# A change to a kernel

A Trainium2 kernel in raw Bass. Each change is traced through the code before it is run; then its result is given, and at the end why.

## The inputs

From the reference program:

~~~python
kernel_name = 'mk_adaln_attn_ffn_d1_seqx_r8_23c13e'
~~~

The reference program's inputs, by name, type and shape:

~~~text
x: float32 [32, 32, 256]
cond_2048: float32 [32, 256]
L0_cond_ada_w: float32 [256, 1536]
L0_cond_ada_b: float32 [1536]
L0_cond_qkv_w: float32 [256, 6144]
L0_cond_qkv_b: float32 [6144]
L0_cond_out_w: float32 [2048, 256]
L0_cond_out_b: float32 [256]
L0_cond_ffn_w1: float32 [256, 1024]
L0_cond_ffn_b1: float32 [1024]
L0_cond_ffn_w2: float32 [1024, 256]
L0_cond_ffn_b2: float32 [256]
L0_attn_Wz: float32 [256, 256]
L0_attn_bz: float32 [256]
L0_attn_Wn: float32 [256, 256]
L0_attn_bn: float32 [256]
L0_cond2_coupling: float32 [256, 256]
L0_cond2_bias: float32 [256]
L0_ffn_Wr: float32 [16, 256]
L0_ffn_br: float32 [16]
L0_ffn_W1: float32 [1024, 256]
L0_ffn_W2: float32 [256, 1024]
~~~

## The kernel

This version passes the check below. Parts that the changes do not touch are left out, as marked.

~~~python
from contextlib import ExitStack
import concourse.bass as bass
from concourse import mybir
ALU = mybir.AluOpType
ACT = mybir.ActivationFunctionType
F32 = mybir.dt.float32
F16 = mybir.dt.float16
BF16 = mybir.dt.bfloat16
AX_X = mybir.AxisListType.X
P = 128
B, T, D = 32, 32, 256
N = B * T
KB = D // P
H, DH = 16, 128
QUAD = 4
NQUAD = H // QUAD
HALF = N // 2
NH = N // HALF
G = N // P
NB4 = P // T
MLP = 4 * D
MB = MLP // P
NBLK, TOPK = 16, 4
LN_EPS = 1e-6
# ... lines 25 to 47 left out
SHIFT1, SCALE1, GATE1, SHIFT2, SCALE2, GATE2 = range(6)
NBANK = 5
# ... lines 50 to 52 left out
USE_OUT = [[28, 29, 32, 37], [33, 34, 38, 39]]
USES_PER_PASS = 40
CSCALE = 64.0
# ... lines 56 to 62 stand in the diff
        def sem(name):
            return ctx.enter_context(nc.semaphore(name))
        bank = [ctx.enter_context(nc.psum_tensor(f"bank{i}", [P, 512], F32)) for i in range(NBANK)]
        score = ctx.enter_context(nc.psum_tensor("score", [P, 2, 512], F32))
        spare = ctx.enter_context(nc.psum_tensor("spare", [P, 512], F32))
        x_sb = sb("x_sb", [P, KB, N])
        cond_sb = sb("cond_sb", [P, KB, B])
# ... lines 70 to 72 left out
        wqk_sb = sb("wqk_sb", [P, QUAD, KB, 2, DH])
        wv_sb = sb("wv_sb", [P, KB, QUAD * DH])
        wo_sb = sb("wo_sb", [P, QUAD, D])
# ... lines 76 to 80 left out
        coup_rest = sb("coup_rest", [P, KB, D])
# ... lines 82 to 85 left out
        ones = sb("ones", [P, P])
        ident = sb("ident", [P, P], BF16)
        ident32 = sb("ident32", [P, P])
        ada = sb("ada", [P, 6, KB, B])
# ... lines 90 to 96 stand in the diff
        x1 = sb("x1", [P, KB, N])
        big = sb("big", [P, 2 * 4096])
# ... lines 99 to 107 stand in the diff
        tok_rstd = sb("tok_rstd", [P, G])
        tok_tmp = sb("tok_tmp", [P, G])
        ao_pair = ao_sb[:].rearrange("p j n -> p (j n)").bitcast(F16).rearrange("p (j c n) -> p j c n", j=QUAD, c=2)
        x1_pair = x1[:].rearrange("p k n -> p (k n)").bitcast(F16).rearrange("p (c k n) -> p c k n", c=2, k=KB)
# ... lines 112 to 114 left out
        wo_pair = pairs_sb[:, 4096:6144].rearrange("p (c j n) -> p c j n", c=2, j=QUAD)
# ... lines 116 to 119 left out
        sc = sb("sc", [P, G, T])
        pe_ = sb("pe_", [P, G, T])
        pn = sb("pn", [P, G, T])
# ... lines 123 to 130 stand in the diff
        tz = sb("tz", [P, HALF])
        tz_of = (tz[:], var[:, 0])
# ... lines 133 to 138 stand in the diff
        zb = square[:, 1]
        f1_pair = wqk_sb[:].rearrange("p j k w d -> p (j k w d)").bitcast(F16).rearrange("p (c n) -> p c n", c=2)
        f2_parts = (wv_sb[:].rearrange("p k n -> p (k n)").bitcast(F16), wo_sb[:].rearrange("p j n -> p (j n)").bitcast(F16))
        w1_pair = f2_sb[:].rearrange("p m n -> p (m n)").bitcast(F16).rearrange("p (c n) -> p c n", c=2)
        w2_pair = f1_sb[:].rearrange("p k n -> p (k n)").bitcast(F16).rearrange("p (c n) -> p c n", c=2)
        h_half = big[:, 0:MB * P].rearrange("p (a n) -> p a n", a=2)
# ... lines 145 to 153 stand in the diff
        qs = sb("qs", [P, 3, KB, B])
        ps = sb("ps", [P, KB * B])
# ... lines 156 to 161 left out
        sq = sb("sq", [P, KB * B])
# ... lines 163 to 175 left out
        def v_(name, j=None):
            a, b = VEC[name]
            return vec[:, a:b] if j is None else vec[:, a + j:a + j + 1]
# ... lines 179 to 181 left out
        ada2_summed = sem("ada2_summed")
        ada1_read = sem("ada1_read")
        ada2_ready = sem("ada2_ready")
        ident32_ready = sem("ident32_ready")
        tok_var_ready = sem("tok_var_ready")
        tok_std_ready = sem("tok_std_ready")
# ... lines 188 to 191 left out
        qk_loaded = [sem(f"qk_loaded{j}") for j in range(QUAD)]
        v_loaded = sem("v_loaded")
        o_loaded = sem("o_loaded")
# ... lines 195 to 205 stand in the diff
        act_step = sem("act_step")
        full = [sem(f"full{i}") for i in range(NBANK)]
        free = [sem(f"free{i}") for i in range(NBANK)]
# ... lines 209 to 216 left out
        high_placed = sem("high_placed")
        ptx_ready = sem("ptx_ready")
# ... lines 219 to 228 stand in the diff
        hid_high_ready = sem("hid_high_ready")
        hid_low_ready = sem("hid_low_ready")
        coup_ready = sem("coup_ready")
        x3_ready = sem("x3_ready")
# ... lines 233 to 256 left out
        coupled = sem("coupled")
        p_ready = sem("p_ready")
# ... lines 259 to 267 stand in the diff
        FILL = {0: W2[24:30], 1: [("logits", 0)], 2: [("logits", 1)], 3: W2[30:38], 4: HID[0:8], 5: HID[8:16],
                6: HID[16:24], 7: MASK[0:4] + W2[38:42], 8: W2[42:48] + HID[24:27], 9: HID[27:35], 10: HID[35:43],
# ... lines 270 to 272 left out
        def bank_of(use):
            return use % NBANK
        def count_of(use, start=0):
            return start * (USES_PER_PASS // NBANK) + use // NBANK + 1
        NPAR = USES_PER_PASS // NBANK
        NSPLIT = len(SPLIT_ORDER)
# ... lines 279 to 285 left out
        def mlp_arrays(t):
# ... lines 287 to 290 left out
            hi, lo = ((f1_pair[:, 0], f1_pair[:, 1]), f2_parts, (w2_pair[:, 0], w2_pair[:, 1]),
                      (w1_pair[:, 0], w1_pair[:, 1]))[f]
            return w, hi[:, s], lo[:, s]
        class Own:
            def __init__(self, eng, semaphore):
                self.eng, self.sem, self.n, self.base = eng, semaphore, 0, 0
            def step(self, ins):
                ins.then_inc(self.sem, 1)
# ... lines 299 to 306 stand in the diff
        def _(sp):
            for n in range(G // 2):
                sp.dma_start(x_tok[:, 2 * n:2 * n + 2], xtok[:, 2 * n:2 * n + 2]).then_inc(x_loaded[n], 16)
            sp.dma_start(wqk_sb[:, 0], wqk[0]).then_inc(qk_loaded[0], 16)
            sp.dma_start(wv_sb[:], wv[0]).then_inc(v_loaded, 16)
            sp.dma_start(adaw_sb[:, :, 2 * D:], ada_w[:, :, 2 * D:]).then_inc(ada2_loaded, 16)
# ... lines 313 to 336 stand in the diff
            sp.wait_ge(stored, 16 * G)
        @block.gpsimd
        def _(pool):
# ... lines 340 to 343 left out
            own.wait()
# ... lines 345 to 355 left out
            def mlp_split_low(t):
                w, high_part, low_part = mlp_arrays(t)
                pool.wait_ge(mlp_high_ready, t + 1)
                nc.gpsimd.tensor_scalar(w, w, WSCALE, None, ALU.mult).then_inc(mlp_scaled, 1)
                pool.wait_ge(mlp_scaled, t + 1)
                nc.gpsimd.tensor_tensor(low_part, w, high_part, ALU.subtract).then_inc(mlp_split, 1)
            for i in range(NQUAD):
# ... lines 363 to 370 stand in the diff
                        s = slice(q * T, (q + 1) * T)
                        pool.wait_ge(high_placed, i * (QUAD * NB4) + NB4 * j + q + 1)
                        nc.gpsimd.tensor_tensor(ptx[s, 1, :, s], pt[s], ptx[s, 0, :, s], ALU.subtract
                                                ).then_inc(ptx_ready, 1)
                for t in range(NSPLIT):
                    split(t)
                    if t == 3:
                        pool.wait_ge(split_ready, i * NSPLIT + t + 1)
                        place_low(0)
                        pool.wait_ge(ptx_ready, i * (QUAD * NB4) + NB4)
                pool.wait_ge(split_ready, i * NSPLIT + NSPLIT)
                for j in range(1, QUAD):
# ... lines 383 to 389 stand in the diff
                pool.wait_ge(ptx_ready, i * (QUAD * NB4) + QUAD * NB4)
            pool.wait_ge(x1_ready, 2 * NH)
# ... lines 392 to 395 left out
        def _(act):
            own = Own(act, act_step)
# ... lines 398 to 416 stand in the diff
                    s = slice(h * HALF, (h + 1) * HALF)
                    act.wait_ge(normed, n * KB + k + 1)
                    nc.scalar.activation(x1_pair[:, 0, k, s], drive[:, k, s], ACT.Copy).then_inc(x1_high_ready, 1)
            def weights_high(i, t):
                w, pair = split_arrays(*SPLIT_ORDER[t])
                kind, part = SPLIT_ORDER[t]
# ... lines 423 to 525 left out
            def empty(use, dst, func, bias=0.0, scale=1.0):
# ... lines 527 to 545 stand in the diff
                        act.wait_ge(hid_low_ready, n - 1)
                    use = USE_F1[h] + m
                    empty(use, gelu_of[n % 2], ACT.Gelu, bias=v_("ffn_b1", m), scale=1.0 / WSCALE)
                    act.wait_ge(free[bank_of(use)], count_of(use) + 1)
# ... lines 550 to 628 left out
        def _(pe):
            def mm(dst, lhsT, rhs, start, stop, **kw):
                return nc.tensor.matmul(dst, lhsT, rhs, start=start, stop=stop, **kw)
            def parts3(dst, a, b):
                return sum3(dst, ((a, b),))
            def sum3(dst, operands, start=True, stop=True):
                for n, (a, b) in enumerate(operands):
                    mm(dst, a[:, 0], b[:, 0], start and n == 0, False)
# ... lines 637 to 652 stand in the diff
                        last = mm(dst[:, (c - first) * B:(c - first + 1) * B], adaw_sb[:, k, c * P:(c + 1) * P], cond_sb[:, k],
                                  k == 0, k == KB - 1)
                return last
            pe.wait_ge(small_loaded, 48)
            ada_chunks(spare, 0, 2 * KB).then_inc(ada_summed, 1)
            pe.wait_ge(ident32_ready, 1)
            for g in range(G):
                pe.wait_ge(tok_normed, g + 1)
                for k in range(KB):
                    last = nc.tensor.transpose(bank[g // 4 * KB + k][:, g % 4 * P:(g % 4 + 1) * P],
                                               x_norm[:, g, k * P:(k + 1) * P], ident32[:])
                    if g % 4 == 3:
# ... lines 665 to 671 stand in the diff
                    return bank[bank_of(use)]
                def taken(use):
                    pe.wait_ge(free[bank_of(use)], i * NPAR + count_of(use) + 1)
                def project(j):
                    pe.wait_ge(split_ready, i * NSPLIT + SPLIT_ORDER.index(("qk", j)) + 1)
                    weights = wqk_pair[:, j % 2].rearrange("p c (k w d) -> p c k w d", k=KB, w=2)
                    for h in range(NH):
                        pe.wait_ge(x1_ready, h + 1)
# ... lines 680 to 701 left out
                def mix(j):
# ... lines 703 to 705 left out
                    pe.wait_ge(ptx_ready, i * (QUAD * NB4) + NB4 * (j + 1))
                    for h in range(NH):
# ... lines 708 to 711 left out
                                          ptx[:, :, g])
# ... lines 713 to 719 stand in the diff
                            taken(USE_PV[j])
                            taken(USE_PV[j] + 1)
# ... lines 722 to 729 stand in the diff
                values(0, 1)
# ... lines 731 to 753 left out
            def fill(use):
                pe.wait_ge(free[bank_of(use)], count_of(use))
                return bank[bank_of(use)]
            def product(use, weights, rhs, nk):
                dst = fill(use)
# ... lines 759 to 771 stand in the diff
                if h == 0:
                    pe.wait_ge(mlp_split, 4)
                weights = f1_pair.rearrange("p c (k n) -> p c k n", k=KB)
                for m in range(MB):
                    dst = fill(USE_F1[h] + m)
                    sum3(dst[:], [(weights[:, :, k, m * P:(m + 1) * P], x1_pair[:, :, k, h * HALF:(h + 1) * HALF])
                                  for k in range(KB)]).then_inc(full[bank_of(USE_F1[h] + m)], 1)
            def output_layer(h):
# ... lines 780 to 785 left out
                for m, ob in order:
                    pe.wait_ge(hid_low_ready, h * MB + m + 1)
                    s = slice(m * D + ob * P, m * D + (ob + 1) * P)
                    hi, lo = (hid_pair[:, m, c, h * HALF:(h + 1) * HALF] for c in range(2))
# ... lines 790 to 792 left out
                    if m == MB - 1:
                        last.then_inc(full[bank_of(USE_F2[h] + ob)], 1)
            def gates(h):
                pe.wait_ge(x3_ready, (h + 1) * KB)
# ... lines 797 to 804 stand in the diff
            output_layer(1)
# ... lines 806 to 811 left out
            def drop(m):
                last = mm(bank[m // 4][:, m % 4 * P:(m % 4 + 1) * P], dropx[:, m * P:(m + 1) * P], ident[:], False, True,
                          skip_group_check=True)
                if m % 4 == 3:
                    last.then_inc(hidden_full, 1)
            def second_layer(part):
                m, ob, c = part // 6, part % 6 // 3, part % 3
                at = m * D + ob * P
# ... lines 820 to 888 left out
        def _(dve):
            own = Own(dve, dve_step)
            V = nc.vector
            V.memset(sq[:, 0:1], 0.0).then_inc(free[NBANK - 1], 1)
            V.memset(eps[:], LN_EPS).then_inc(eps_ready, 1)
            own.step(V.memset(lg[:, NBLK:], BIG))
            def mod(c, k, h):
                nb = HALF // T
# ... lines 897 to 940 stand in the diff
            for g in range(G):
                if g == 0:
                    own.wait()
# ... lines 944 to 964 left out
            def add_ada(src, first, last):
                return V.tensor_tensor(
                    ada[:, first:last].rearrange("p a k b -> p (a k) b"),
                    src[:, first * KB * B:last * KB * B].rearrange("p (a b) -> p a b", b=B),
                    v_("ada_b")[:, first * KB:last * KB].unsqueeze(2).broadcast_to([P, (last - first) * KB, B]), ALU.add)
# ... lines 970 to 973 left out
            for h in range(NH):
# ... lines 975 to 979 left out
                for k in range(KB):
                    dve.wait_ge(free[h * KB + k], 1)
                    V.tensor_tensor(tok(drive[:, k, s]), tok(drive[:, k, s]), mod(SHIFT1, k, h), ALU.add
                                    ).then_inc(normed, 1)
                for k in range(KB):
                    dve.wait_ge(x1_high_ready, h * KB + k + 1)
                    last = V.tensor_tensor(x1_pair[:, 1, k, s], drive[:, k, s], x1_pair[:, 0, k, s], ALU.subtract)
                    if k < KB - 1:
                        own.step(last)
# ... lines 989 to 999 stand in the diff
            for i in range(NQUAD):
                own.n, own.base = 0, i * STEPS + start
                for w, name in enumerate(("q_b", "k_b", "v_b")):
                    V.tensor_scalar(pass_b[:, w], vec[:, i * QUAD + VEC[name][0]:(i + 1) * QUAD + VEC[name][0]], WSCALE, None,
                                    ALU.mult).then_inc(bias_ready, 1)
# ... lines 1005 to 1014 left out
                def low_proj(j, k):
                    h, w = k // 2, k % 2
                    hi, lo = (qk_sb[:, j % 2, w, c, h * HALF:(h + 1) * HALF] for c in range(2))
# ... lines 1018 to 1042 left out
                def low_pv(j):
                    for h in range(NH):
                        hi, lo = (ao_pair[:, j, c, h * HALF:(h + 1) * HALF] for c in range(2))
# ... lines 1046 to 1055 stand in the diff
                low_values(2)
                normalise(0)
# ... lines 1058 to 1071 left out
                add_heads(0, 0)
                normalise(3)
# ... lines 1074 to 1108 stand in the diff
                s = slice(h * HALF, (h + 1) * HALF)
                for ob in range(KB):
# ... lines 1111 to 1120 stand in the diff
                    n = h * KB + ob
                    use = USE_GRU[h] + 2 * ob
                    twice, four = npos[:], zb
                    dve.wait_ge(tn_ready, n + 1)
                    dve.wait_ge(free[bank_of(use)], count_of(use) + 1)
                    own.step(V.scalar_tensor_tensor(twice, nneg_of[n % 2], 1.0, nn_of[n % 2], ALU.add, ALU.add))
                    dve.wait_ge(free[bank_of(use + 1)], count_of(use + 1) + 1)
# ... lines 1128 to 1158 left out
            own.wait()
            own.step(V.tensor_copy(coup_parts[0][:], coup_rest[:]))
            own.wait()
            own.step(V.tensor_tensor(coup_parts[1][:], coup_rest[:], coup_parts[0][:], ALU.subtract))
            own.wait()
# ... lines 1164 to 1176 stand in the diff
            min_gru(0)
            residual(1)
            V.tensor_copy(qn[:], cond_sb[:]).then_inc(q_ready, 1)
# ... lines 1180 to 1330 left out
def kernel(**inputs):
# ... lines 1332 to 1340 left out
    arrays = {
        "xtok": a["x"].reshape(G, P, D).swapaxes(0, 1),
        "xT": rows(a["x"].transpose(2, 0, 1).reshape(D, N)),
        "condT": rows(a["cond_2048"].T),
        "ada_w": rows(a["L0_cond_ada_w"]),
# ... lines 1346 to 1351 stand in the diff
        "wo": a["L0_cond_out_w"].reshape(H, DH, D).transpose(1, 0, 2),
        "ffn_w1": rows(a["L0_cond_ffn_w1"]),
# ... lines 1354 to 1359 left out
        "w2T": rows(a["L0_ffn_W2"].T),
    }
# ... lines 1362 to 1367 stand in the diff
    got = r.results[0]["out_0_dram"].reshape(P, KB, T, B)
    return np.ascontiguousarray(got.transpose(3, 2, 1, 0).reshape(B, T, D))
~~~

## The check

Each version is built for the chip and then run in the instruction-level simulator with its race detector on. The run must end, and the outputs must be finite and agree with the reference within bounds. A version can fail by a data race, a semaphore race, a deadlock, NaN or inf, wrong values, a read of memory that it has not written, or a refusal by the build. The simulator fills memory that was never written with NaN and refuses most reads of bytes that still belong to an earlier tile.

## Change 1, to the kernel above

~~~diff
--- before.py
+++ after.py
@@ -56,7 +56,7 @@
 SPLIT_ORDER = [("qk", 0), ("v", 0), ("v", 1), ("qk", 1), ("qk", 2), ("o", 0), ("o", 1), ("qk", 3)]
 WSCALE = 16.0
 DROP = -2.0 ** 24
-def build(nc, xtok, xT, condT, ada_w, vecs, br, wqk, wv, wo, ffn_w1, ffn_w2, wzT, wnT, coupT, wrT, w1T, w2T, out):
+def build(nc, xtok, xT, condT, ada_w, vecs, gate_b, out_b, gate_rows, br, wqk, wv, wo, ffn_w1, ffn_w2, wzT, wnT, coupT, wrT, w1T, w2T, out):
     with ExitStack() as ctx:
         def sb(name, shape, dt=F32):
             return ctx.enter_context(nc.sbuf_tensor(name, shape, dt))
@@ -90,7 +90,6 @@
         centred = sb("centred", [P, KB, HALF])
         square = sb("square", [P, KB, HALF])
         var = sb("var", [P, NH, HALF])
-        newton = coup_rest[:].rearrange("p k n -> p (k n)")
         rstd = sb("rstd", [P, NH, HALF])
         eps = sb("eps", [P, 1])
         eps_log = sb("eps_log", [P, 1])
@@ -99,9 +98,19 @@
         qk_sb = big[:, 0:4096].bitcast(F16).rearrange("p (r w c n) -> p r w c n", r=2, w=2, c=2)
         v_sb = big[:, 4096:8192].bitcast(F16).rearrange("p (g c n) -> p g c n", g=G, c=2)
         adaw_sb = big[:, 4096:4096 + KB * 6 * D].rearrange("p (k n) -> p k n", k=KB)
+        drive = sb("drive", [P, KB, N])
+        drive_flat = drive[:].rearrange("p k n -> p (k n)")
         ao_sb = sb("ao_sb", [P, QUAD, N])
         x_tok = ao_sb[:, 0:2].rearrange("p j (g n) -> p (j g) n", n=D)
         x_norm = ao_sb[:, 2:4].rearrange("p j (g n) -> p (j g) n", n=D)
+        x2_norm = ao_sb[:, 0:2].rearrange("p j (g n) -> p (j g) n", n=D)
+        x3 = ao_sb[:, 2:4]
+        gate_tok = drive_flat.rearrange("p (g n) -> p g n", n=D)
+        gate_row = rstd[0:B, 0, 0:D]
+        gate_bias = rstd[0:B, 0, D:2 * D]
+        out_bias = rstd[:, 1, 0:D]
+        xtok_of = (centred[:].rearrange("p k (g n) -> p (k g) n", n=D), square[:].rearrange("p k (g n) -> p (k g) n", n=D))
+        tok_shift = sb("tok_shift", [P, G])
         tok_stats = sb("tok_stats", [P, G, 6])
         tok_mv = sb("tok_mv", [P, G, 2])
         tok_std = sb("tok_std", [P, G])
@@ -123,8 +132,9 @@
         pt = sb("pt", [P, G, T])
         sraw = sb("sraw", [P, G, T])
         ptx = sb("ptx", [P, 2, G, P], F16)
-        acc = sb("acc", [P, KB, N])
+        acc = sb("acc", [P, G, D])
         hb = sb("hb", [P, KB])
+        b2_scaled = sb("b2_scaled", [P, KB])
         bn_neg = sb("bn_neg", [P, KB])
         bn_twice = sb("bn_twice", [P, KB])
         nn_ = sb("nn_", [P, HALF])
@@ -133,6 +143,7 @@
         nn_of = (nn_[:], var[:, 1])
         wscale = tz
         tn = sb("tn", [P, HALF])
+        heads_of = (nn_[:], tn[:])
         nneg_of = (tn[:], square[:, 0])
         npos = sb("npos", [P, HALF])
         za = sb("za", [P, HALF])
@@ -145,9 +156,6 @@
         h_pair = big[:, MB * P:2 * MB * P].bitcast(F16).rearrange("p (c m n) -> p c m n", c=2, m=MB)
         hid_pair = big[:, :].bitcast(F16).rearrange("p (m c n) -> p m c n", m=MB, c=2)
         gelu_of = (npos[:], za[:])
-        centred_of = ((centred[:, 0], centred[:, 1]), (nn_[:], tn[:]))
-        square_of = ((square[:, 0], square[:, 1]), (npos[:], za[:]))
-        drive = sb("drive", [P, KB, N])
         drive_pair = sb("drive_pair", [P, 2, T, KB * B], F16)
         c2_shifted = sb("c2_shifted", [P, KB])
         scaled_eye = sb("scaled_eye", [P, P], F16)
@@ -195,11 +203,6 @@
         ones_ready = sem("ones_ready")
         ident_ready = sem("ident_ready")
         ada_summed = sem("ada_summed")
-        mean_ready = sem("mean_ready")
-        var_ready = sem("var_ready")
-        centred_ready = sem("centred_ready")
-        square_ready = sem("square_ready")
-        rstd_ready = sem("rstd_ready")
         x1_ready = sem("x1_ready")
         dve_step = sem("dve_step")
         pool_step = sem("pool_step")
@@ -219,10 +222,22 @@
         eps_ready = sem("eps_ready")
         normed = sem("normed")
         x1_high_ready = sem("x1_high_ready")
-        scaled_ready = sem("scaled_ready")
         w_high_ready = sem("w_high_ready")
         split_ready = sem("split_ready")
+        pool_scaled = sem("pool_scaled")
         x2_ready = sem("x2_ready")
+        xtok_loaded = sem("xtok_loaded")
+        bias_rows_loaded = sem("bias_rows_loaded")
+        gate_row_ready = sem("gate_row_ready")
+        gate_row_stored = sem("gate_row_stored")
+        gate_loaded = sem("gate_loaded")
+        heads_gated = sem("heads_gated")
+        ln_step = sem("ln_step")
+        tok_scale_ready = sem("tok_scale_ready")
+        x2_normed = sem("x2_normed")
+        x2_turned = sem("x2_turned")
+        turned_read = sem("turned_read")
+        residual_step = sem("residual_step")
         mlp_scaled = sem("mlp_scaled")
         mlp_high_ready = sem("mlp_high_ready")
         mlp_split = sem("mlp_split")
@@ -259,9 +274,10 @@
         out_ready = sem("out_ready")
         stored = sem("stored")
         AFTER = NQUAD * USES_PER_PASS
-        USE_F1 = [AFTER, AFTER + MB + KB]
-        USE_GRU = [AFTER + 2 * MB + KB, AFTER + 2 * (MB + KB) + 2 * KB]
-        USE_F2 = [AFTER + MB, AFTER + 2 * MB + KB + 2 * KB]
+        USE_X2 = [AFTER, AFTER + KB + MB]
+        USE_F1 = [AFTER + KB, AFTER + 3 * KB + MB]
+        USE_F2 = [AFTER + 2 * KB + MB, AFTER + 5 * KB + 2 * MB]
+        USE_GRU = [AFTER + 3 * KB + 2 * MB, AFTER + 6 * KB + 2 * MB]
         HID = [("hidden", part) for part in range(6 * MB)]
         MASK = [("mask", m) for m in range(MB)]
         W2 = [("out", part) for part in range(6 * MB)]
@@ -299,8 +315,6 @@
                 self.n += 1
             def wait(self):
                 self.eng.wait_ge(self.sem, self.base + self.n)
-        def var_bank(n):
-            return spare[:] if n % NH == 0 else score[:, 0]
         s8 = score[:].rearrange("p a (g s) -> p (a g) s", g=4)
         block = ctx.enter_context(nc.Block())
         @block.sync
@@ -313,24 +327,33 @@
             for j in range(1, QUAD):
                 sp.dma_start(wqk_sb[:, j], wqk[j]).then_inc(qk_loaded[j], 16)
             sp.dma_start(wo_sb[:], wo[:, 0:QUAD]).then_inc(o_loaded, 16)
+            for part in range(2):
+                sp.dma_start(xtok_of[part], xtok[:, part * G // 2:(part + 1) * G // 2]).then_inc(xtok_loaded, 16)
+            sp.dma_start(gate_bias, gate_b).then_inc(bias_rows_loaded, 16)
+            sp.dma_start(out_bias, out_b).then_inc(bias_rows_loaded, 16)
             sp.dma_start(x_sb[:], xT).then_inc(xT_loaded, 16)
             for dst, src in ((br_sb, br), (f1_sb, ffn_w1), (f2_sb, ffn_w2), (wz_sb, wzT), (wn_sb, wnT),
                              (coup_sb, coupT), (wr_sb, wrT), (w1_sb, w1T), (w2_sb, w2T)):
                 sp.dma_start(dst[:], src).then_inc(late_loaded, 16)
-            with sp.Fori(0, NQUAD - 1) as i:
+            for i in range(NQUAD - 1):
                 for t, (kind, part) in enumerate(SPLIT_ORDER):
                     if (kind, part) in (("v", 0), ("o", 0)):
                         continue
                     sp.wait_ge(split_ready, i * NSPLIT + t + 1)
                     if kind == "qk":
-                        sp.dma_start(wqk_sb[:, part],
-                                     wqk[bass.ds(i * QUAD + QUAD + part, 1)].rearrange("a p k w d -> (a p) k w d")
-                                     ).then_inc(qk_loaded[part], 16)
+                        sp.dma_start(wqk_sb[:, part], wqk[(i + 1) * QUAD + part]).then_inc(qk_loaded[part], 16)
                     elif kind == "v":
-                        sp.dma_start(wv_sb[:], wv[bass.ds(i + 1, 1)].rearrange("a p k n -> (a p) k n")
-                                     ).then_inc(v_loaded, 16)
+                        sp.dma_start(wv_sb[:], wv[i + 1]).then_inc(v_loaded, 16)
                     else:
-                        sp.dma_start(wo_sb[:], wo[:, bass.ds(i * QUAD + QUAD, QUAD)]).then_inc(o_loaded, 16)
+                        sp.dma_start(wo_sb[:], wo[:, (i + 1) * QUAD:(i + 2) * QUAD]).then_inc(o_loaded, 16)
+                if i == 0:
+                    sp.wait_ge(gate_row_ready, 1)
+                    sp.dma_start(gate_rows, gate_row).then_inc(gate_row_stored, 16)
+                    sp.wait_ge(gate_row_stored, 16)
+                    for b in range(NB4):
+                        sp.dma_start(gate_tok[b * T:(b + 1) * T],
+                                     gate_rows.rearrange("(g b) d -> b g d", b=NB4)[b].unsqueeze(0).broadcast_to([T, G, D])
+                                     ).then_inc(gate_loaded, 16)
             for g in range(G):
                 sp.wait_ge(out_ready, KB * (g + 1))
                 sp.dma_start(out[:, :, g * P:(g + 1) * P], osb[:, :, g * P:(g + 1) * P]).then_inc(stored, 16)
@@ -363,8 +386,8 @@
                 def split(t):
                     w, pair = split_arrays(*SPLIT_ORDER[t])
                     pool.wait_ge(w_high_ready, i * NSPLIT + t + 1)
-                    nc.gpsimd.tensor_scalar(w, w, WSCALE, None, ALU.mult).then_inc(scaled_ready, 1)
-                    pool.wait_ge(scaled_ready, i * NSPLIT + t + 1)
+                    nc.gpsimd.tensor_scalar(w, w, WSCALE, None, ALU.mult).then_inc(pool_scaled, 1)
+                    pool.wait_ge(pool_scaled, i * NSPLIT + t + 1)
                     nc.gpsimd.tensor_tensor(pair[:, 1], w, pair[:, 0], ALU.subtract).then_inc(split_ready, 1)
                 def place_low(j):
                     for q in range(NB4):
@@ -383,7 +406,7 @@
                     place_low(j)
                     if i == NQUAD - 1:
                         pool.wait_ge(ptx_ready, i * (QUAD * NB4) + NB4 * (j + 1))
-                        parts = ((0, 1), (2, 3), (4, 5, 6, 7))[j - 1]
+                        parts = ((0, 1), (2,), (3, 4, 5, 6, 7))[j - 1]
                         for t in parts:
                             mlp_split_low(t)
                         pool.wait_ge(mlp_split, parts[-1] + 1)
@@ -398,19 +421,6 @@
             act.dma_start(cond_sb[:], condT).then_inc(small_loaded, 16)
             act.dma_start(adaw_sb[:, :, 0:2 * D], ada_w[:, :, 0:2 * D]).then_inc(small_loaded, 16)
             act.dma_start(vec[:], vecs).then_inc(small_loaded, 16)
-            def squares(n):
-                for k in range(KB):
-                    act.wait_ge(centred_ready, n * KB + k + 1)
-                    nc.scalar.activation(square_of[n % NH][k], centred_of[n % NH][k], ACT.Square).then_inc(square_ready, 1)
-            def log_table():
-                nc.scalar.activation(eps_log[:], eps[:], ACT.Ln)
-            def logs(n):
-                h = n % NH
-                act.wait_ge(var_ready, n + 1)
-                own.step(nc.scalar.activation(rstd[:, h], var_bank(n), ACT.Ln, bias=eps[:]))
-                own.step(nc.scalar.activation(var[:, h], var_bank(n), ACT.Identity, bias=eps[:]))
-            def roots(n):
-                nc.scalar.activation(rstd[:, n % NH], rstd[:, n % NH], ACT.Exp, scale=-0.5).then_inc(rstd_ready, 1)
             def x1_high(n):
                 h = n % NH
                 for k in range(KB):
@@ -527,19 +537,36 @@
                 act.wait_ge(full[bank_of(use)], count_of(use))
                 nc.scalar.activation(dst, bank[bank_of(use)][:], func, bias=bias, scale=scale
                                      ).then_inc(free[bank_of(use)], 1)
-            log_table()
-            for h in range(NH):
-                squares(h)
-            for h in range(NH):
-                logs(h)
-                own.wait()
-                roots(h)
+            nc.scalar.activation(eps_log[:], eps[:], ACT.Sqrt)
+            def root_x2(h):
+                gs = slice(h * G // 2, (h + 1) * G // 2)
+                act.wait_ge(tok_var_ready, 1 + (h + 1) * G // 2)
+                nc.scalar.activation(tok_std[:, gs], tok_mv[:, gs, 1], ACT.Sqrt, bias=eps[:]).then_inc(tok_std_ready, 1)
+            def normalise_x2(h):
+                act.wait_ge(tok_scale_ready, h + 1)
+                for g in range(h * G // 2, (h + 1) * G // 2):
+                    nc.scalar.activation(x2_norm[:, g], acc[:, g], ACT.Identity, bias=tok_shift[:, g:g + 1],
+                                         scale=tok_rstd[:, g:g + 1]).then_inc(x2_normed, 1)
+            def empty_x2(h):
+                for k in range(KB):
+                    use = USE_X2[h] + k
+                    act.wait_ge(full[bank_of(use)], count_of(use))
+                    nc.scalar.activation(x3[:, k, h * HALF:(h + 1) * HALF], bank[bank_of(use)][:], ACT.Copy
+                                         ).then_inc(free[bank_of(use)], 1)
+            root_x2(0)
+            normalise_x2(0)
+            empty_x2(0)
             x1_high(NH)
+            root_x2(1)
+            nc.scalar.activation(eps_log[:], eps[:], ACT.Gelu)
             for h in range(NH):
                 for m in range(MB):
                     n = h * MB + m
                     if n == 2:
+                        normalise_x2(1)
+                    if n == MB:
                         x1_high(NH + 1)
+                        empty_x2(1)
                     if n == MB:
                         mlp_highs(8, 16)
                     if n >= 2:
@@ -637,16 +664,6 @@
                     mm(dst, a[:, 0], b[:, 1], False, False)
                     last = mm(dst, a[:, 1], b[:, 0], False, stop and n == len(operands) - 1)
                 return last
-            def mean_of(src, n):
-                h = n % NH
-                for k in range(KB):
-                    last = mm(score[:, h], ones[:], src[:, k, h * HALF:(h + 1) * HALF], k == 0, k == KB - 1)
-                last.then_inc(mean_ready, 1)
-            def var_of(n):
-                for k in range(KB):
-                    pe.wait_ge(square_ready, n * KB + k + 1)
-                    last = mm(var_bank(n), ones[:], square_of[n % NH][k], k == 0, k == KB - 1)
-                last.then_inc(var_ready, 1)
             def ada_chunks(dst, first, last_chunk):
                 for c in range(first, last_chunk):
                     for k in range(KB):
@@ -665,7 +682,9 @@
                         last.then_inc(turned, 1)
             pe.wait_ge(ada2_loaded, 16)
             pe.wait_ge(ada1_read, 1)
-            ada_chunks(spare[:, 2 * KB * B:], 2 * KB, 6 * KB).then_inc(ada2_summed, 1)
+            for k in range(KB):
+                mm(spare[0:B, 0:D], cond_sb[:, k], adaw_sb[:, k, 2 * D:3 * D], k == 0, k == KB - 1)
+            ada_chunks(spare[:, D:], 3 * KB, 6 * KB).then_inc(ada2_summed, 1)
             with pe.Fori(0, NQUAD) as i:
                 def fill(use):
                     pe.wait_ge(free[bank_of(use)], i * NPAR + count_of(use))
@@ -713,7 +732,6 @@
                         last.then_inc(full[bank_of(use)], 1)
                 def out_project(pair, c, js):
                     use = USE_OUT[pair][c]
-                    h, ob = c // KB, c % KB
                     first, end = js[0] == 2 * pair, js[-1] == 2 * pair + 1
                     if c == 0:
                         for j in js:
@@ -722,8 +740,13 @@
                         if (pair, first) == (0, True):
                             pe.wait_ge(split_ready, i * NSPLIT + SPLIT_ORDER.index(("o", 1)) + 1)
                     dst = fill(use) if first else bank[bank_of(use)]
-                    last = sum3(dst[:], [(wo_pair[:, :, j, ob * P:(ob + 1) * P], ao_pair[:, j, :, h * HALF:(h + 1) * HALF])
-                                         for j in js], first, end)
+                    for g in (2 * c, 2 * c + 1):
+                        for n, j in enumerate(js):
+                            at, begin = dst[:, g % 2 * D:(g % 2 + 1) * D], first and n == 0 and g % 2 == 0
+                            hi, lo = (ao_pair[:, j, part, g * P:(g + 1) * P] for part in range(2))
+                            mm(at, hi, wo_pair[:, 0, j], begin, False, skip_group_check=True)
+                            mm(at, hi, wo_pair[:, 1, j], False, False, skip_group_check=True)
+                            last = mm(at, lo, wo_pair[:, 0, j], False, end and n == len(js) - 1, skip_group_check=True)
                     if end:
                         last.then_inc(full[bank_of(use)], 1)
                 project(0)
@@ -759,13 +782,24 @@
                 for k in range(nk):
                     last = mm(dst[:], weights(k), rhs(k), k == 0, k == nk - 1)
                 last.then_inc(full[bank_of(use)], 1)
-            for h in range(NH):
-                pe.wait_ge(x2_ready, KB * (h + 1))
-                if h == 0:
-                    pe.wait_ge(ones_ready, 1)
-                mean_of(acc, h)
-            for h in range(NH):
-                var_of(h)
+            def turn_x2(h):
+                for k in range(KB):
+                    dst = fill(USE_X2[h] + k)
+                    for g in range(h * G // 2, (h + 1) * G // 2):
+                        pe.wait_ge(x2_ready, g + 1)
+                        last = nc.tensor.transpose(dst[:, g % 4 * P:(g % 4 + 1) * P], acc[:, g, k * P:(k + 1) * P], ident32[:])
+                    last.then_inc(full[bank_of(USE_X2[h] + k)], 1)
+            def turn_normed(h):
+                if h:
+                    pe.wait_ge(turned_read, KB * h)
+                for g in range(h * G // 2, (h + 1) * G // 2):
+                    pe.wait_ge(x2_normed, g + 1)
+                    for k in range(KB):
+                        last = nc.tensor.transpose(score[:, k, g % 4 * P:(g % 4 + 1) * P], x2_norm[:, g, k * P:(k + 1) * P],
+                                                   ident32[:])
+                last.then_inc(x2_turned, 1)
+            turn_x2(0)
+            turn_normed(0)
             pe.wait_ge(late_loaded, 9 * 16)
             def hidden_layer(h):
                 pe.wait_ge(x1_ready, NH + h + 1)
@@ -797,8 +831,10 @@
                 for ob in range(KB):
                     for w, weights in enumerate((wn_sb, wz_sb)):
                         product(USE_GRU[h] + 2 * ob + w, lambda k: weights[:, k, ob * P:(ob + 1) * P],
-                                lambda k: acc[:, k, h * HALF:(h + 1) * HALF], KB)
+                                lambda k: x3[:, k, h * HALF:(h + 1) * HALF], KB)
             hidden_layer(0)
+            turn_normed(1)
+            turn_x2(1)
             output_layer(0)
             hidden_layer(1)
             gates(0)
@@ -897,44 +933,6 @@
                 return ada[:, c, k, h * nb:(h + 1) * nb].unsqueeze(2).broadcast_to([P, nb, T])
             def tok(ap):
                 return ap.rearrange("p (b t) -> p b t", t=T)
-            def centre(src, n):
-                h = n % NH
-                dve.wait_ge(mean_ready, n + 1)
-                for k in range(KB):
-                    V.tensor_tensor(centred_of[h][k], src[:, k, h * HALF:(h + 1) * HALF], score[:, h], ALU.subtract
-                                    ).then_inc(centred_ready, 1)
-            def normalised(n, dst):
-                h = n % NH
-                s = slice(h * HALF, (h + 1) * HALF)
-                dve.wait_ge(rstd_ready, n + 1)
-                own.step(V.tensor_tensor(newton, rstd[:, h], rstd[:, h], ALU.mult))
-                own.wait()
-                own.step(V.scalar_tensor_tensor(newton, newton, -0.5, var[:, h], ALU.mult, ALU.mult))
-                own.wait()
-                own.step(V.scalar_tensor_tensor(rstd[:, h], newton, 1.5, rstd[:, h], ALU.add, ALU.mult))
-                own.wait()
-                for k in range(KB):
-                    own.step(V.tensor_tensor(dst[:, k, s], centred_of[h][k], rstd[:, h], ALU.mult))
-            def modulate(n, shift, scale, dst, apart=False):
-                h = n % NH
-                s = slice(h * HALF, (h + 1) * HALF)
-                own.wait()
-                for k in range(KB):
-                    own.step(V.tensor_tensor(tok(dst[:, k, s]), tok(dst[:, k, s]), mod(scale, k, h), ALU.mult))
-                own.wait()
-                for k in range(KB):
-                    last = V.tensor_tensor(tok(dst[:, k, s]), tok(dst[:, k, s]), mod(shift, k, h), ALU.add)
-                    if apart:
-                        last.then_inc(normed, 1)
-                    elif k < KB - 1:
-                        own.step(last)
-                if apart:
-                    for k in range(KB):
-                        dve.wait_ge(x1_high_ready, n * KB + k + 1)
-                        last = V.tensor_tensor(x1_pair[:, 1, k, s], dst[:, k, s], x1_pair[:, 0, k, s], ALU.subtract)
-                        if k < KB - 1:
-                            own.step(last)
-                last.then_inc(x1_ready, 1)
             for g in range(G):
                 dve.wait_ge(x_loaded[g // 2], 16)
                 own.step(V.bn_stats(tok_stats[:, g], x_tok[:, g]))
@@ -989,11 +987,80 @@
                 last.then_inc(x1_ready, 1)
             def late_start():
                 dve.wait_ge(ada2_summed, 1)
-                add_ada(spare, GATE1, GATE2 + 1).then_inc(ada2_ready, 1)
+                dve.wait_ge(bias_rows_loaded, 32)
+                V.tensor_tensor(gate_row, spare[0:B, 0:D], gate_bias, ALU.add).then_inc(ada2_ready, 1)
+                add_ada(spare[:, D - 3 * KB * B:], SHIFT2, GATE2 + 1).then_inc(ada2_ready, 1)
+                V.tensor_scalar(acc[:], out_bias.unsqueeze(1).broadcast_to([P, G, D]), WSCALE ** 2, None, ALU.mult
+                                ).then_inc(ada2_ready, 1)
+                dve.wait_ge(ada2_ready, 3)
+                V.tensor_scalar(gate_row, gate_row, WSCALE ** -2, None, ALU.mult).then_inc(gate_row_ready, 1)
+                V.tensor_scalar(ada[:, SCALE2], ada[:, SCALE2], 1.0, None, ALU.add).then_inc(ada2_ready, 1)
+                V.tensor_scalar(ada[:, GATE2], ada[:, GATE2], 1.0 / WSCALE, None, ALU.mult).then_inc(ada2_ready, 1)
+                V.tensor_scalar(b2_scaled[:], v_("ffn_b2"), WSCALE, None, ALU.mult).then_inc(ada2_ready, 1)
+            ln = Own(dve, ln_step)
+            def pair_of(c):
+                return acc[:, 2 * c:2 * c + 2].rearrange("p g n -> p (g n)")
+            def gate_of(c):
+                return gate_tok[:, 2 * c:2 * c + 2].rearrange("p g n -> p (g n)")
+            def close_heads(c):
+                use = USE_OUT[0][c]
+                if c == 0:
+                    dve.wait_ge(gate_loaded, 16 * NB4)
+                    dve.wait_ge(xtok_loaded, 32)
+                dve.wait_ge(free[bank_of(use)], (NQUAD - 1) * NPAR + count_of(use) + 1)
+                ln.step(V.tensor_tensor(pair_of(c), pair_of(c), gate_of(c), ALU.mult))
+                ln.wait()
+                ln.step(V.tensor_tensor(pair_of(c), pair_of(c),
+                                        xtok_of[c // 2][:, c % 2 * 2:c % 2 * 2 + 2].rearrange("p g n -> p (g n)"), ALU.add))
+            def last_heads(c):
+                use = USE_OUT[1][c]
+                dve.wait_ge(full[bank_of(use)], (NQUAD - 1) * NPAR + count_of(use))
+                if c >= 2:
+                    ln.wait()
+                V.tensor_tensor(heads_of[c % 2], bank[bank_of(use)][:], gate_of(c), ALU.mult).then_inc(free[bank_of(use)], 1)
+                dve.wait_ge(free[bank_of(use)], (NQUAD - 1) * NPAR + count_of(use) + 1)
+                ln.wait()
+                V.tensor_tensor(pair_of(c), pair_of(c), heads_of[c % 2], ALU.add).then_inc(x2_ready, 2)
+                dve.wait_ge(x2_ready, 2 * c + 2)
+                for g in (2 * c, 2 * c + 1):
+                    ln.step(V.bn_stats(tok_stats[:, g], acc[:, g]))
+            def token_var(h):
+                ln.wait()
+                for g in range(h * G // 2, (h + 1) * G // 2):
+                    V.bn_aggr(tok_mv[:, g], tok_stats[:, g]).then_inc(tok_var_ready, 1)
+            def token_scale(h):
+                gs = slice(h * G // 2, (h + 1) * G // 2)
+                dve.wait_ge(tok_std_ready, h + 2)
+                ln.step(V.reciprocal(tok_rstd[:, gs], tok_std[:, gs]))
+                ln.wait()
+                ln.step(V.tensor_tensor(tok_tmp[:, gs], tok_rstd[:, gs], tok_rstd[:, gs], ALU.mult))
+                ln.wait()
+                ln.step(V.scalar_tensor_tensor(tok_tmp[:, gs], tok_mv[:, gs, 1], LN_EPS, tok_tmp[:, gs], ALU.add, ALU.mult))
+                ln.wait()
+                ln.step(V.tensor_scalar(tok_tmp[:, gs], tok_tmp[:, gs], -0.5, 1.5, ALU.mult, ALU.add))
+                ln.wait()
+                ln.step(V.tensor_tensor(tok_rstd[:, gs], tok_tmp[:, gs], tok_rstd[:, gs], ALU.mult))
+                ln.wait()
+                V.scalar_tensor_tensor(tok_shift[:, gs], tok_mv[:, gs, 0], -1.0, tok_rstd[:, gs], ALU.mult, ALU.mult
+                                       ).then_inc(tok_scale_ready, 1)
+            def modulate(h):
+                s = slice(h * HALF, (h + 1) * HALF)
+                dve.wait_ge(x2_turned, h + 1)
                 for k in range(KB):
-                    V.tensor_copy(acc[:, k], v_("out_b", k).broadcast_to([P, N])).then_inc(ada2_ready, 1)
-                dve.wait_ge(ada2_ready, 1 + KB)
-                V.tensor_scalar(ada[:, SCALE2], ada[:, SCALE2], 1.0, None, ALU.add).then_inc(ada2_ready, 1)
+                    V.tensor_tensor(tok(drive[:, k, s]), tok(score[:, k]), mod(SCALE2, k, h), ALU.mult
+                                    ).then_inc(turned_read, 1)
+                for k in range(KB):
+                    dve.wait_ge(turned_read, h * KB + k + 1)
+                    V.tensor_tensor(tok(drive[:, k, s]), tok(drive[:, k, s]), mod(SHIFT2, k, h), ALU.add
+                                    ).then_inc(normed, 1)
+            def x1_low(h):
+                s = slice(h * HALF, (h + 1) * HALF)
+                for k in range(KB):
+                    dve.wait_ge(x1_high_ready, (NH + h) * KB + k + 1)
+                    last = V.tensor_tensor(x1_pair[:, 1, k, s], drive[:, k, s], x1_pair[:, 0, k, s], ALU.subtract)
+                    if k < KB - 1:
+                        ln.step(last)
+                last.then_inc(x1_ready, 1)
             STEPS = QUAD * 4
             PAIRS = 4 * QUAD + G + NH * QUAD
             start = own.n
@@ -1046,10 +1113,9 @@
                         low(USE_PV[j] + h, hi, lo, pass_b[:, 2, j:j + 1])
                 def add_heads(pair, c):
                     use = USE_OUT[pair][c]
-                    a = acc[:, c % KB, c // KB * HALF:(c // KB + 1) * HALF]
+                    a = pair_of(c)
                     dve.wait_ge(full[bank_of(use)], i * NPAR + count_of(use))
-                    V.scalar_tensor_tensor(a, bank[bank_of(use)][:], WSCALE ** -2, a, ALU.mult, ALU.add
-                                           ).then_inc(free[bank_of(use)], 1)
+                    V.tensor_tensor(a, bank[bank_of(use)][:], a, ALU.add).then_inc(free[bank_of(use)], 1)
                 low_projs(0)
                 low_values(0, 1)
                 shift(0)
@@ -1074,35 +1140,41 @@
                 add_heads(0, 1)
                 low_pv(2)
                 add_heads(0, 2)
-                low_pv(3)
-                add_heads(0, 3)
-                for c in range(KB * NH):
-                    add_heads(1, c)
+                if i < NQUAD - 1:
+                    low_pv(3)
+                    add_heads(0, 3)
+                    for c in range(KB * NH):
+                        add_heads(1, c)
+                else:
+                    for c in range(3):
+                        close_heads(c)
+                    low_pv(3)
+                    last_heads(0)
+                    last_heads(1)
+                    token_var(0)
+                    add_heads(0, 3)
+                    token_scale(0)
+                    close_heads(3)
+                    last_heads(2)
                 assert own.n == STEPS and pairs[0] == PAIRS
             own.n, own.base = start + NQUAD * STEPS, 0
-            for use in range(AFTER - NBANK, AFTER):
-                dve.wait_ge(free[bank_of(use)], count_of(use) + 1)
+            dve.wait_ge(ada2_ready, 6)
+            modulate(0)
+            x1_low(0)
+            last_heads(3)
+            token_var(1)
             dve.wait_ge(xT_loaded, 16)
-            dve.wait_ge(ada2_ready, 2 + KB)
-            for h in range(NH):
-                s = slice(h * HALF, (h + 1) * HALF)
-                for ob in range(KB):
-                    own.step(V.tensor_tensor(tok(acc[:, ob, s]), tok(acc[:, ob, s]), mod(GATE1, ob, h), ALU.mult))
-                own.wait()
-                for ob in range(KB):
-                    V.tensor_tensor(acc[:, ob, s], acc[:, ob, s], x_sb[:, ob, s], ALU.add).then_inc(x2_ready, 1)
-            dve.wait_ge(x2_ready, KB * NH)
-            for h in range(NH):
-                centre(acc, h)
-            for h in range(NH):
-                normalised(h, drive)
-                modulate(NH + h, SHIFT2, SCALE2, drive, True)
+            token_scale(1)
             def hidden_lows(h):
                 for m in range(MB):
                     n = h * MB + m
+                    if n == MB - 1:
+                        modulate(1)
                     hi, lo = (hid_pair[:, m, c, h * HALF:(h + 1) * HALF] for c in range(2))
                     dve.wait_ge(hid_high_ready, n + 1)
                     V.tensor_tensor(lo, gelu_of[n % 2], hi, ALU.subtract).then_inc(hid_low_ready, 1)
+                if h == 0:
+                    x1_low(1)
             def wait_full(use):
                 dve.wait_ge(full[bank_of(use)], count_of(use))
             def residual(h):
@@ -1111,10 +1183,11 @@
                     use = USE_F2[h] + ob
                     wait_full(use)
                     tmp = centred[:, ob]
-                    V.scalar_tensor_tensor(tok(tmp), tok(bank[bank_of(use)][:]), 1.0 / WSCALE, mod(GATE2, ob, h),
-                                           ALU.mult, ALU.mult).then_inc(free[bank_of(use)], 1)
+                    dve.wait_ge(free[bank_of(USE_X2[h] + ob)], count_of(USE_X2[h] + ob) + 1)
+                    V.scalar_tensor_tensor(tok(tmp), tok(bank[bank_of(use)][:]), b2_scaled[:, ob:ob + 1], mod(GATE2, ob, h),
+                                           ALU.add, ALU.mult).then_inc(free[bank_of(use)], 1)
                     dve.wait_ge(free[bank_of(use)], count_of(use) + 1)
-                    V.tensor_tensor(acc[:, ob, s], acc[:, ob, s], tmp, ALU.add).then_inc(x3_ready, 1)
+                    V.tensor_tensor(x3[:, ob, s], x3[:, ob, s], tmp, ALU.add).then_inc(x3_ready, 1)
             def min_gru(h):
                 s = slice(h * HALF, (h + 1) * HALF)
                 for ob in range(KB):
@@ -1164,13 +1237,6 @@
             V.tensor_scalar(bn_neg[:], v_("bn"), -1.0, None, ALU.mult).then_inc(coup_ready, 1)
             V.tensor_scalar(bn_twice[:], v_("bn"), 2.0, None, ALU.mult).then_inc(coup_ready, 1)
             V.tensor_scalar(hb[:], v_("bz"), 0.5, None, ALU.mult).then_inc(coup_ready, 1)
-            bias2 = sq[:].rearrange("p (k b) -> p k b", k=KB)
-            own.step(V.tensor_tensor(bias2, ada[:, GATE2], v_("ffn_b2").unsqueeze(2).broadcast_to([P, KB, B]), ALU.mult))
-            own.wait()
-            for k in range(KB):
-                own.step(V.tensor_tensor(tok(acc[:, k]), tok(acc[:, k]),
-                                         bias2[:, k].unsqueeze(2).broadcast_to([P, B, T]), ALU.add))
-            own.wait()
             residual(0)
             hidden_lows(1)
             dve.wait_ge(hid_low_ready, NH * MB)
@@ -1346,6 +1412,8 @@
         "vecs": np.concatenate([column(v) for v in (
             a["L0_cond_ada_b"], *a["L0_cond_qkv_b"].reshape(3, -1), a["L0_cond_out_b"], a["L0_cond_ffn_b1"],
             a["L0_cond_ffn_b2"], a["L0_attn_bz"], a["L0_attn_bn"], a["L0_cond2_bias"])], axis=1),
+        "gate_b": np.repeat(a["L0_cond_ada_b"][None, 2 * D:3 * D], B, axis=0),
+        "out_b": np.repeat(a["L0_cond_out_b"][None], P, axis=0),
         "br": np.repeat(a["L0_ffn_br"][None], P, axis=0),
         "wqk": qkv[:, :, 0:2].transpose(3, 1, 0, 2, 4),
         "wv": qkv[:, :, 2].reshape(KB, P, NQUAD, QUAD * DH).transpose(2, 1, 0, 3),
@@ -1362,6 +1430,7 @@
     arrays = {k: np.ascontiguousarray(v) for k, v in arrays.items()}
     nc = bacc.Bacc("TRN2", target_bir_lowering=False, num_devices=1)
     args = [nc.dram_tensor(k, v.shape, mybir.dt.from_np(v.dtype), kind="ExternalInput").ap() for k, v in arrays.items()]
+    args.insert(7, nc.dram_tensor("gate_rows", (B, D), F32, kind="Internal").ap())
     out = nc.dram_tensor("out_0_dram", (P, KB, N), F32, kind="ExternalOutput").ap()
     build(nc, *args, out)
     r = run_bass_kernel_spmd(nc, [arrays], core_ids=[0])
~~~

### Trace

1. Hunks in order.
- `build` gains `gate_b, out_b, gate_rows`.
- `newton` is dropped.
- New views: `gate_tok` over `drive`; `x2_norm` and `x3` over `ao_sb`; gate and bias rows in `rstd`; `xtok_of` over `centred` and `square`.
- `acc` becomes [P, G, D]. `tok_shift` and `b2_scaled` are new, 40 bytes per partition in all.
- Old LN semaphores go and new ones come.
- USE numbers are renumbered with USE_X2.
- SP: extra loads, an unrolled loop, and the gate row through DRAM.
- Pool: a renamed semaphore, and part 3 moves to the last trip.
- ACT: token-wise root, normalise and empty.
- PE: a gate row in `spare`, a token-major `out_project`, `turn_x2` and `turn_normed`.
- DVE: `late_start`, head closing, token LN, `modulate`, residual.
- Host: two arrays and an Internal tensor.

2. Argument order. The dict gives xtok, xT, condT, ada_w, vecs, gate_b, out_b, then br. `args.insert(7, ...)` puts `gate_rows` eighth, which matches the signature.

3. Gate row in `spare`. The matmul has lhsT `cond_sb[:, k]` [128, 32] and rhs 256 wide, so it writes partitions 0..31, columns 0..255. `ada_chunks(spare[:, D:], 6, 12)` writes columns 256..447. Its starts clear written-bits over the bank, but the gate sum is complete and its data stays. `add_ada(spare[:, 64:], 3, 6)` slices 192:384, which is columns 256..447. The indices agree. `spare` is read by two instructions now, and only the second count of `ada2_ready` covers both. A PE wait on that semaphore is not among the printed lines, so nothing is concluded from it.

4. `late_start` counts. The gate row, `add_ada` and the `acc` fill make 3, then `dve.wait_ge(ada2_ready, 3)`, then three more make 6, and the tail waits 6. The gate row is scaled by 1/256 after that wait. `gate_row_ready` follows, so SP stores finished data. SP then waits `gate_row_stored` 16 before reading DRAM, and the four broadcasts give `gate_loaded` 64 = 16 * NB4. `"(g b) d -> b g d"` at b=q picks batch 4g+q, and partitions 32q..32q+31 of group g hold exactly that batch.

5. Does the gate load overwrite a live `drive`? The first LN's low parts read `drive` on DVE after `x1_high_ready`, so ACT's reads are done. `late_start`'s call site is left out; `acc` needs it before the first `add_heads` of pass 0. The load then lies behind `gate_row_ready`, which DVE posts later in its queue. `late_start` itself waits on early loads and `ada2_summed`, and no cycle shows.

6. Token-major `out_project`. Bank c holds groups 2c and 2c+1, 256 columns each. `begin` is true only for g even, n 0, first. That clears the whole bank's bits. The odd group's first matmul finds clear bits and overwrites, the idiom the Trainium skill's PSUM page allows for disjoint columns. With js=[2] then [3] the second call starts nothing and adds. For c=0,1 the groups lie in half 0, for c=2,3 in half 1, the same halves as the former `c // KB`, so the two wait lines cover no less than before.

7. Values. Banks carry 256 times the product. `acc` starts at 256 times out_b; `close_heads` multiplies by gate/256 and adds x; `last_heads` adds bank times gate/256. FFN: the bank is 16 times too large, `b2_scaled` is 16*b2 and GATE2 is divided by 16. The algebra holds.

8. Last pass order on DVE: closes 0..2, `low_pv(3)`, last 0 and 1 (uses 33, 34), `add_heads(0, 3)` (37), close 3, last 2 (38). Could PE be stuck? Use 37 is bank 2, freed by `add_heads(0, 2)`. Uses 38 and 39 are banks 3 and 4, freed by `last_heads(0)` and `(1)`. None waits on 37 being emptied. `close_heads` waits the free count past its own `add_heads`, so its in-place product reads landed data. `last_heads` waits `ln` before adding.

9. `x2_ready` grows by 2 per pair on one instruction: 2, 4, 6, 8; PE waits g+1. The skill's overview says compute semaphores go by 1, which could make the builder object. Only this engine increments it and the waits are thresholds, so the count itself is sound. The refusal remains a small risk.

10. `ao_sb` reuse. `x2_norm` groups 0..3 overwrite j=0. ACT writes them after `tok_scale_ready` 1, which DVE posts after `add_heads(0, 3)` has seen pair 0's last bank full. PE matmuls complete in order, so j=0,1 are fully read. `x3` overwrites j=2,3 after `full` of use 160, which PE issues after use 39. Closed.

11. Does `modulate(0)` destroy gate rows still needed? It writes `drive[:, k, 0:512]`, flat 0..511 and 1024..1535, groups 0,1,4,5. Still to be read is `gate_of(3)`, groups 6,7, flat 1536..2047. No overlap. `modulate(1)` writes 1536..2047 after `last_heads(3)` waited for its product. This closes at the call order `modulate(0)`, `x1_low(0)`, `last_heads(3)`.

12. Uses: X2[0] 160,161; F1[0] 162..169; X2[1] 170,171; F2[0] 172,173; F1[1] 174..181; GRU[0] 182..185; F2[1] 186,187; GRU[1] 188..191. PE issues in that order, with no gap. Use 164 (bank 4) waits for `last_heads(3)`, which DVE reaches after `x1_low(0)`. Use 170 (bank 0) waits for 165, freed by Gelu n=3.

13. Cycle across engines in the first half. ACT: `normalise_x2(1)` at n=2 waits `tok_scale_ready` 2, which needs `root_x2(1)`, issued before the loop at `tok_var_ready` 9. DVE reaches `token_scale(1)` without the FFN. PE's use 169 needs Gelu n=2 only, then `turn_normed(1)` with `turned_read` 2. DVE lows 0..6 run, then `modulate(1)` waits `x2_turned` 2. ACT n=7 needs `hid_low_ready` 6, already given. At n=8 ACT waits `normed` 8 and X2[1] full, both posted without it. `x1_low(1)` then gives `x1_ready` 4, which Pool and `hidden_layer(1)` want. No cycle. Pool's later work is left out, but `mlp_highs(8, 16)` sits at n=8 as before.

14. Pool's parts (2,), (3..7) only delay t=3; PE waits `mlp_split` 4 at `hidden_layer(0)`. `score` is rewritten for half 1 only after both half-0 reads, by `turned_read`. `residual` waits ACT's emptying of X2 before touching `x3`; `centred` was last read as x in `close_heads(1)`.

15. Weighing: no certain fault is met in the printed lines. Remaining doubts are unseen waits on `ada2_ready`, unseen uses of `acc` or `rstd`, and the step of 2. The riskiest new access is `modulate(0)` over `gate_tok`, closed by its half-0 slices missing `gate_of(3)`. The forecast is a pass.

Verdict before the run: it passes the check (chance of passing: 77 in 100).

### Result

The version passed the check. It also gave the right result on a Trainium2 chip.

## Why change 1 passed

A near version deadlocked:

~~~text
DeadlockException: Deadlock detected!
simulate(): machine quiescent with 54 timeline(s) still parked — deadlock:
  core 0 I-1084: parked on SemWait { wait: SyncWait { sync_type: semaphore, id: 129, ant_name: Some("full0"), wait_mode: sem_ge_imm, wait_value: Some(34), wait_reg: None }, receive_overhead_ns: 8 }
  core 0 I-121: parked on SemWait { wait: SyncWait { sync_type: semaphore, id: 202, ant_name: Some("out_ready"), wait_mode: sem_ge_imm, wait_value: Some(2), wait_reg: None }, receive_overhead_ns: 0 }
[cut]
~~~

From that version to this one:

~~~diff
--- before.py
+++ after.py
@@ -227,5 +227,4 @@
         pool_scaled = sem("pool_scaled")
         x2_ready = sem("x2_ready")
-        x2_taken = sem("x2_taken")
         xtok_loaded = sem("xtok_loaded")
         bias_rows_loaded = sem("bias_rows_loaded")
@@ -554,5 +553,5 @@
                     act.wait_ge(full[bank_of(use)], count_of(use))
                     nc.scalar.activation(x3[:, k, h * HALF:(h + 1) * HALF], bank[bank_of(use)][:], ACT.Copy
-                                         ).then_inc(x2_taken, 1)
+                                         ).then_inc(free[bank_of(use)], 1)
             root_x2(0)
             normalise_x2(0)
@@ -1172,9 +1171,9 @@
                     if n == MB - 1:
                         modulate(1)
-                    if n == MB:
-                        x1_low(1)
                     hi, lo = (hid_pair[:, m, c, h * HALF:(h + 1) * HALF] for c in range(2))
                     dve.wait_ge(hid_high_ready, n + 1)
                     V.tensor_tensor(lo, gelu_of[n % 2], hi, ALU.subtract).then_inc(hid_low_ready, 1)
+                if h == 0:
+                    x1_low(1)
             def wait_full(use):
                 dve.wait_ge(full[bank_of(use)], count_of(use))
@@ -1185,5 +1184,5 @@
                     wait_full(use)
                     tmp = centred[:, ob]
-                    dve.wait_ge(x2_taken, h * KB + ob + 1)
+                    dve.wait_ge(free[bank_of(USE_X2[h] + ob)], count_of(USE_X2[h] + ob) + 1)
                     V.scalar_tensor_tensor(tok(tmp), tok(bank[bank_of(use)][:]), b2_scaled[:, ob:ob + 1], mod(GATE2, ob, h),
                                            ALU.add, ALU.mult).then_inc(free[bank_of(use)], 1)
~~~

The easiest place to break is the bank hand-over from `turn_x2` to `hidden_layer(0)`. USE_X2[0] is 160 and 161. Use 160 is bank 0, where `count_of(160)` is 33. F1[0] begins at 162, so bank 0 comes round at use 165 (m = 3). There `fill` waits for `free0` to reach `count_of(165)` = 34, and only the emptying of use 160 can supply that count. In the passing version, `.then_inc(free[bank_of(use)], 1)` in `empty_x2` gives it.

The near version incremented `x2_taken` there instead. `free0` then stays at 33 and PE parks before use 165. No later `full0` arrives.

The message fits: I-1084 is parked on `full0` >= 34, which is `count_of(165)`. This is likely ACT's Gelu `empty` for that use; the message gives no line. I-121, waiting for `out_ready` >= 2, is SP's first `sp.wait_ge(out_ready, KB * (g + 1))`, a downstream victim.

The matching change in `residual` waits on the same `free` count of the X2 use.

The rule comes from the code: each use of a bank must return exactly one `free` count, because `fill` derives its threshold from the use number.

The trace in hindsight. The forecast was right. Steps 12 and 13 decided it: the use list and the walk across engines. 

Step 12 is incomplete. It follows 164 and 170 but never states that 165 waits for 160, freed by `empty_x2`; that is the link the near version lacked.

The result settles step 9's doubt: the increment of 2 on `x2_ready` was built and ran, also on the chip. It also clears the doubts about unseen waits on `ada2_ready` and unseen uses of `acc` and `rstd`, as far as this run goes. Steps 3, 5 and 13 leaned in part on left-out lines, the call site of `late_start` and Pool's later work among them.

To carry over. When bank uses are inserted into a numbered ring whose `fill` threshold comes from the use number, check for each new use that its reader increments that bank's `free` semaphore, and follow the bank to its next use.
